# A change to a kernel

A Trainium2 kernel in raw Bass. Each change is traced through the code before it is run; then its result is given, and at the end why.

## The inputs

From the reference program:

~~~python
kernel_name = 'mk_dlrm_tower_d1_rec_r8_b840f8'
~~~

The reference program's inputs, by name, type and shape:

~~~text
dense_ctx: float32 [512, 16]
ids: int32 [512, 27]
tbl_0: float32 [12500, 128]
tbl_1: float32 [125000, 128]
tbl_2: float32 [1250, 128]
tbl_3: float32 [12500, 128]
tbl_4: float32 [12500, 128]
tbl_5: float32 [12500, 128]
tbl_6: float32 [1250, 128]
tbl_7: float32 [1000, 128]
tbl_8: float32 [1000, 128]
tbl_9: float32 [12500, 128]
tbl_10: float32 [1250, 128]
tbl_11: float32 [1250, 128]
tbl_12: float32 [12500, 128]
tbl_13: float32 [1250, 128]
tbl_14: float32 [1000, 128]
tbl_15: float32 [12500, 128]
tbl_16: float32 [1250, 128]
tbl_17: float32 [12500, 128]
tbl_18: float32 [1000, 128]
tbl_19: float32 [1250, 128]
tbl_20: float32 [1250, 128]
tbl_21: float32 [1000, 128]
tbl_22: float32 [1000, 128]
tbl_23: float32 [1250, 128]
tbl_24: float32 [1000, 128]
tbl_25: float32 [1000, 128]
tbl_26: float32 [1000, 128]
W_top1: float32 [3823, 512]
b_top1: float32 [512]
W_top2: float32 [512, 256]
b_top2: float32 [256]
W_top3: float32 [256, 1]
~~~

## The kernel

This version passes the check below. Lines that stand in the diff are not repeated here, as marked.

~~~python
import concourse.bass as bass
from concourse import mybir
from contextlib import ExitStack
P = 128
B, F, D = 512, 27, 128
# ... lines 6 to 38 stand in the diff
HALF = QUAD // 2
# ... lines 40 to 60 stand in the diff
    ctx = ExitStack()
    with ctx:
        def sb(name, shape, dt=fp32):
            return ctx.enter_context(nc.sbuf_tensor(name, shape, dt))
        def bank(name):
            return ctx.enter_context(nc.psum_tensor(name, [P, 512], fp32))
        def sem(name):
            return ctx.enter_context(nc.semaphore(name))
# ... lines 69 to 92 stand in the diff
        ids_float = w_lo[0:GF, HOT0 - 1, :]
# ... lines 94 to 108 stand in the diff
        lookup_copied = sem("lookup_copied")
        const_loaded = sem("const_loaded")
# ... lines 111 to 117 stand in the diff
        hi_ready = sem("hi_ready")
        split_ready = sem("split_ready")
        feature_summed = sem("feature_summed")
        w_loaded = [sem(f"w_loaded{i}") for i in range(W_SLOTS)]
        w_hi_ready = sem("w_hi_ready")
# ... lines 123 to 143 stand in the diff
            return range(*TURNS[n]) if n < len(TURNS) else range(0)
        def split_home(i, of):
            kind, k = SPLITS[i]
            return of[:, W0 + k, :] if kind == "t" else of[:, k, :]
        def raw_home(i):
            return w_raw[:, i % W_SLOTS, :]
        def ones(q):
            b = q % HOT_SLOTS
            return (w_hi, w_lo)[b // 6][:, HOT0 + b % 6, :]
# ... lines 153 to 173 stand in the diff
            def load_w(n):
                if n >= W_SLOTS:
                    sp.wait_ge(w_lo_ready, n - W_SLOTS + 1)
                dst = raw_home(n)
                kind, k = SPLITS[n]
                if kind == "t":
                    half = VC // 2 * D
                    src = tables[GX * GF + k // 2].rearrange("(p c) d -> p (c d)", p=P)[:, k % 2 * half:(k % 2 + 1) * half]
                elif k < F:
                    src = w1_emb[k * D:(k + 1) * D, :]
                elif k < NW:
                    src = w1_rest[(k - F) * P:(k - F + 1) * P, :]
                else:
                    dst = dst.rearrange("p (c n) -> p c n", c=2)
                    src = w2[(k - NW) * 2 * P:(k - NW + 1) * 2 * P, :].rearrange("(c k) n -> k c n", c=2)
# ... lines 189 to 213 stand in the diff
            nc.gpsimd.memset(ident[:], 0.0).then_inc(ident_zeroed, 1)
            pool.wait_ge(ident_zeroed, 1)
            nc.gpsimd.affine_select(out=ident[:], in_=ident[:], compare_op=ALU.not_equal, fill=1.0, base=0,
                                    pattern=[[-1, P]], channel_multiplier=1).then_inc(ident_ready, 1)
            nc.gpsimd.iota(table_row[:], pattern=[[1, VC]], base=0, channel_multiplier=VC,
                           allow_small_or_imprecise_dtypes=True).then_inc(rows_numbered, 1)
            pool.wait_ge(ids_loaded, 16)
            for i, n in enumerate(GATHERS):
                t, g = SEQ[n]
                if i >= ROW_SLOTS:
                    pool.wait_ge(transposed, i - ROW_SLOTS + 1)
                for c in range(GF):
                    f = g * GF + c
                    nc.gpsimd.indirect_dma_start(
                        out=rows[:, i % ROW_SLOTS, c, :], out_offset=None, in_=tables[f][:, :],
                        in_offset=bass.IndirectOffsetOnAxis(ap=idx[:, t, f:f + 1], axis=0),
                    ).then_inc(gathered[i % ROW_SLOTS], 16)
        @block.scalar
# ... lines 232 to 285 stand in the diff
                split_hi(n)
                for w in w_turn(n):
                    if w >= HI_AT_START:
# ... lines 289 to 321 stand in the diff
                                        ALU.subtract).then_inc(w_lo_ready, 1)
# ... lines 323 to 372 stand in the diff
            dve.wait_ge(look_ids_loaded, 16)
            nc.vector.tensor_copy(ids_float, ids_int).then_inc(look_ids_ready, 1)
            dve.wait_ge(rows_numbered, 1)
            for half in range(LO_AT_START):
                for q in range(half * VC // 2, (half + 1) * VC // 2):
                    build_ones(q)
                split_w_lo(half)
            for n in range(N):
                split(n)
                for w in w_turn(n):
                    if w >= LO_AT_START:
# ... lines 384 to 403 stand in the diff
                i = GATHERS.index(n)
                pe.wait_ge(gathered[i % ROW_SLOTS], 16 * GF * (i // ROW_SLOTS + 1))
                if i >= TR_BANKS:
                    pe.wait_ge(split_ready, GATHERS[i - TR_BANKS] + 1)
                for c in range(GF):
                    last = nc.tensor.transpose(tr_ps[i % TR_BANKS][:, c * P:(c + 1) * P], rows[:, i % ROW_SLOTS, c, :], ident[:])
                last.then_inc(transposed, 1)
            def look_up(q, low):
                c, k = divmod(q, VC)
                half, v = 2 * c + k // (VC // 2), slice(k % (VC // 2) * D, (k % (VC // 2) + 1) * D)
                if not low:
                    pe.wait_ge(ones_built, q + 1)
                pe.wait_ge(w_lo_ready if low else w_hi_ready, DONE["t", half])
                if c == 2 and k == 0:
                    pe.wait_ge(lookup_copied, 1)
                mm = nc.tensor.matmul(look_ps[c][:], (w_lo if low else w_hi)[:, W0 + half, v], ones(q),
                                      start=k == 0 and not low, stop=k == VC - 1 and low)
                if low:
# ... lines 422 to 504 stand in the diff
                if n in GATHERS:
                    transpose_group(n)
                for q in range(built(n - 2), built(n - 1)) if n else ():
                    for low in (False, True):
                        look_up(q, low)
# ... lines 510 to 539 stand in the diff
    from concourse.bass_utils import run_bass_kernel_spmd as run
    nc = bacc.Bacc("TRN2", target_bir_lowering=False, num_devices=1, dynamic_dma_scratch_size=SCRATCH)
    arrays = {}
    def dram(name, a):
        arrays[name] = a = np.ascontiguousarray(a)
        return nc.dram_tensor(name, a.shape, mybir.dt.from_np(a.dtype), kind="ExternalInput").ap()
    w1 = np.asarray(inputs["W_top1"])
    emb_rows, pairs = F * D, F * (F - 1) // 2
# ... lines 548 to 557 stand in the diff
        dram("ids_t_dram", np.asarray(inputs["ids"]).T),
        [dram(f"tbl_{f}_dram", inputs[f"tbl_{f}"]) for f in range(GX * GF)]
        + [dram(f"tbl_{f}_dram", np.concatenate([inputs[f"tbl_{f}"], np.zeros((V - len(inputs[f"tbl_{f}"]), D), w1.dtype)]))
           for f in range(GX * GF, F)],
# ... lines 562 to 574 stand in the diff
~~~

## The check

Each version is built for the chip and then run in the instruction-level simulator with its race detector on. The run must end, and the outputs must be finite and agree with the reference within bounds. A version can fail by a data race, a semaphore race, a deadlock, NaN or inf, wrong values, a read of memory that it has not written, or a refusal by the build. The simulator fills memory that was never written with NaN and refuses most reads of bytes that still belong to an earlier tile.

## Change 1, to the kernel above

~~~diff
--- before.py
+++ after.py
@@ -6,33 +6,37 @@
 NDENSE = 16
 H1, H2 = 512, 256
 T = B // P
+U = T // 2
+PB = 2 * P
 GF = 3
 G = F // GF
 ROW_SLOTS = 6
-TR_BANKS = 3
-W_SLOTS = 5
-SPLIT_SLOTS = 6
-SM_SLOTS = 2
+TR_BANKS = 2
+W_SLOTS = 8
+SPLIT_SLOTS = 3
 SCRATCH = 4096
-N = T * G
 GX = G - 1
 VC = 8
 V = VC * P
 CHUNKS = GF * VC
 HOT_SLOTS = 12
-SEQ = ((0, 0), (1, 0), (0, 1), (1, 1), (0, 2), (0, 3), (1, 2), (0, 4), (0, 5), (0, 6), (1, 3), (0, 7), (0, GX),
-       (1, 4), (1, 5), (1, GX), (1, 6), (1, 7))
-SEQ += tuple((t, g) for t in (2, 3) for g in (0, GX, 1, 2, 3, 4, 5, 6, 7))
+ORDER = ((0, 1, 2, 3, 4, 5, GX, 6, 7), (0, 1, 2, 3, 4, 5, 6, GX, 7))
+GROUPS = tuple((u, g) for u in range(U) for g in ORDER[u])
+SEQ = tuple((t, g) for u, g in GROUPS for t in ((None,) if g == GX else (2 * u, 2 * u + 1)))
+N = len(SEQ)
+GROUP_OF = tuple(i for i, (u, g) in enumerate(GROUPS) for _ in range(1 if g == GX else 2))
+END = tuple(max(n for n in range(N) if GROUP_OF[n] == i) for i in range(len(GROUPS)))
 FIRST = tuple(min(n for n in range(N) if SEQ[n][0] == t) for t in range(T))
 LAST = tuple(max(n for n in range(N) if SEQ[n][0] == t) for t in range(T))
 GATHERS = tuple(n for n in range(N) if SEQ[n][1] != GX)
-HELD = 11
+HELD = 6
 FIRST_HALF = 1
-BETWEEN = 3
-BLOCKS = ((0, 11), (11, 18), (18, 23), (23, 27))
-NZ = len(BLOCKS)
-AUX = 1 + NDENSE
-ROW0 = (0, 0, 0, AUX)
+KD = (F - 1) // 2
+NZ = 3
+FR = F // NZ
+PAIRS = FR * KD
+SPARE = P - PAIRS
+DENSE = ((2, PAIRS + 1, 0, SPARE - 1), (1, PAIRS, SPARE - 1, NDENSE - SPARE + 1))
 NW = F + NZ
 NA = NW + 2
 QUAD = 32
@@ -40,21 +44,24 @@
 ETI = P * F + QUAD - F
 W0 = NA - 2 * GF
 HOT0 = W0 - HOT_SLOTS // 2
-SPLITS, TURNS = (), ()
-for n_ in range(NA // 2):
-    more = (("t", 0), ("t", 1), ("w", 0), ("w", 1), ("w", 2), ("t", 2)) if n_ == 0 else (("w", 1 + 2 * n_), ("w", 2 + 2 * n_))
-    more += (("t", 2 + n_ // 2),) if n_ in (2, 4, 6) else ()
+W_ORDER = tuple(g * GF + c for g in ORDER[0] for c in range(GF)) + tuple(range(F, NA))
+HOT_FIRST = min(W_ORDER.index(k) for k in range(HOT0 - 1, NA))
+SPLITS = (("t", 0), ("t", 1), ("w", 0), ("w", 1), ("w", 2), ("t", 2))
+HI_AT_START, LO_AT_START = 5, 2
+TURNS = ((0, len(SPLITS)),)
+for n_ in range(1, (NA - 1) // 2 + 2):
+    more = tuple(("w", k) for k in W_ORDER[1 + 2 * n_:3 + 2 * n_])
+    more += (("t", 3 + n_ // 2),) if n_ in (1, 3, 5) else ()
     TURNS += ((len(SPLITS), len(SPLITS) + len(more)),)
     SPLITS += more
-HI_AT_START, LO_AT_START = 5, 2
 assert sorted(SPLITS) == [("t", i) for i in range(2 * GF)] + [("w", i) for i in range(NA)]
 DONE = {x: i + 1 for i, x in enumerate(SPLITS)}
-assert all(e * (e - a) + r <= P for (a, e), r in zip(BLOCKS, ROW0))
+ALL_SPLIT = len(TURNS) - 1
 def features_summed(n):
-    return min(GF * max(n, min(n + 1, 2)), GF * N - HELD)
+    return min(sum(min(GF, max(0, n - e) + (n > e)) for e in END), GF * len(GROUPS) - HELD)
 def built(n):
     return min(VC + 2 * (n + 1), CHUNKS)
-def build(nc, ids, ids_t, tables, w1_emb, w1_rest, w2, b2, w3, dense_t, scratch, out):
+def build(nc, ids, ids_t, tables, w1_emb, w1_rest, w2, b2_w3, dense_t, scratch, out):
     fp32, fp32r, u32, i32 = mybir.dt.float32, mybir.dt.float32r, mybir.dt.uint32, mybir.dt.int32
     ACT = mybir.ActivationFunctionType
     ALU = mybir.AluOpType
@@ -69,24 +76,23 @@
         idx = sb("idx", [P, T, F], u32)
         ident = sb("ident", [P, P])
         rows = sb("rows", [P, ROW_SLOTS, GF, D])
-        emb_hi = sb("emb_hi", [P, SPLIT_SLOTS, GF, P], fp32r)
-        emb_lo = sb("emb_lo", [P, SPLIT_SLOTS, GF, P], fp32r)
-        emb_sm = sb("emb_sm", [P, SM_SLOTS, ETI])
+        emb_hi = sb("emb_hi", [P, SPLIT_SLOTS, GF, 2, P], fp32r)
+        emb_lo = sb("emb_lo", [P, SPLIT_SLOTS, GF, 2, P], fp32r)
+        emb_sm = sb("emb_sm", [P, 2, ETI])
         w_hi = sb("w_hi", [P, NA, H1], fp32r)
         w_lo = sb("w_lo", [P, NA, H1], fp32r)
         w_raw = sb("w_raw", [P, W_SLOTS, H1])
-        dots = sb("dots", [P, F, QUAD])
-        h1 = w_raw[:, 0, :]
-        z = sb("z", [P, NZ, P])
-        z_hi = sb("z_hi", [P, NZ, P], fp32r)
-        z_lo = sb("z_lo", [P, NZ, P], fp32r)
-        b2_sb = sb("b2_sb", [P, H2])
-        w3_sb = sb("w3_sb", [P, H2])
-        h1t_hi = sb("h1t_hi", [P, H1 // P, P], fp32r)
-        h1t_lo = sb("h1t_lo", [P, H1 // P, P], fp32r)
-        h2 = sb("h2", [P, H2])
-        y = sb("y", [P, T])
-        y_t = w_raw[0:T, 1, 0:P]
+        late = w_raw[:].rearrange("p s n -> p (s n)")
+        h2 = late[:, 0:2 * PB].rearrange("p (m b) -> p m b", m=2)
+        z = late[:, 2 * PB:2 * PB + NZ * PB].rearrange("p (r t b) -> p r t b", r=NZ, t=2)
+        dots = late[:, 4 * H1:4 * H1 + F * QUAD].rearrange("p (g i) -> p g i", g=F)
+        y = late[0:1, 6 * H1:6 * H1 + B]
+        z_hi = sb("z_hi", [P, NZ, 2, P], fp32r)
+        z_lo = sb("z_lo", [P, NZ, 2, P], fp32r)
+        ends = sb("ends", [P, 4])
+        b2_sb, w3_sb = ends[:, 0:2], ends[:, 2:4]
+        h1t_hi = sb("h1t_hi", [P, 2, 2 * PB], fp32r)
+        h1t_lo = sb("h1t_lo", [P, 2, 2 * PB], fp32r)
         looked_up = sb("looked_up", [P, GF, B])
         ids_int = looked_up[0:GF, 0, :].bitcast(i32)
         one_row = w_hi[0:GF, HOT0 - 1, 0:GF * P]
@@ -94,15 +100,15 @@
         table_row = sb("table_row", [P, VC])
         tr_ps = [bank(f"tr_ps{i}") for i in range(TR_BANKS)]
         dot_ps = [bank(f"dot_ps{i}") for i in range(2)]
-        h1_ps = [bank(f"h1_ps{i}") for i in range(2)]
-        h2_ps = bank("h2_ps")
+        h1_ps = [[bank(f"h1_ps{u}{i}") for i in range(2)] for u in range(U)]
+        h2_ps = dot_ps
+        y_ps = dot_ps[0]
         look_ps = (dot_ps[0], dot_ps[1], dot_ps[0])
-        id_ps = (h2_ps, h1_ps[0], h1_ps[1])
+        id_ps = (h1_ps[1][0], h1_ps[1][1], h1_ps[1][0])
         ids_loaded = sem("ids_loaded")
         look_ids_loaded = sem("look_ids_loaded")
         look_ids_ready = sem("look_ids_ready")
         ids_spread = sem("ids_spread")
-        ids_copied = sem("ids_copied")
         rows_numbered = sem("rows_numbered")
         ones_built = sem("ones_built")
         ones_used = sem("ones_used")
@@ -111,7 +117,7 @@
         ident_zeroed = sem("ident_zeroed")
         ident_ready = sem("ident_ready")
         pads_ready = sem("pads_ready")
-        z_zeroed = sem("z_zeroed")
+        z_set = sem("z_set")
         gathered = [sem(f"gathered{i}") for i in range(ROW_SLOTS)]
         transposed = sem("transposed")
         emb_sm_ready = sem("emb_sm_ready")
@@ -123,21 +129,18 @@
         w_lo_ready = sem("w_lo_ready")
         dots_done = sem("dots_done")
         dots_copied = sem("dots_copied")
-        dots_stored = [sem(f"dots_stored{r}") for r in range(NZ)]
+        dots_stored = [sem(f"dots_stored{q}") for q in range(2)]
         dense_loaded = sem("dense_loaded")
-        z_loaded = [sem(f"z_loaded{h}") for h in range(2)]
+        z_loaded = [sem(f"z_loaded{r}") for r in range(NZ)]
         z_hi_ready = sem("z_hi_ready")
         z_ready = sem("z_ready")
         h1_done = sem("h1_done")
-        h1_ready = sem("h1_ready")
-        h1t_done = sem("h1t_done")
         h1t_hi_ready = sem("h1t_hi_ready")
         h1t_ready = sem("h1t_ready")
         h2_done = sem("h2_done")
-        h2_out = sem("h2_out")
+        h2_ready = [sem(f"h2_ready{m}") for m in range(2)]
+        y_done = sem("y_done")
         y_ready = sem("y_ready")
-        y_t_done = sem("y_t_done")
-        y_t_ready = sem("y_t_ready")
         out_stored = sem("out_stored")
         block = ctx.enter_context(nc.Block())
         def w_turn(n):
@@ -153,21 +156,24 @@
         def values(n):
             t, g = SEQ[n]
             if g == GX:
-                return looked_up[:, :, t * P:(t + 1) * P]
+                u = GROUPS[GROUP_OF[n]][0]
+                return looked_up[:, :, u * PB:(u + 1) * PB]
             return tr_ps[GATHERS.index(n) % TR_BANKS][:, 0:GF * P].rearrange("p (f b) -> p f b", f=GF)
-        def h1t_ps(t, h):
-            return dot_ps[h][:, 0:H1 // 2] if t == T - 1 else h2_ps[:, h * H1 // 2:(h + 1) * H1 // 2]
-        def after(n, k):
-            return LAST.index(n - k) if n - k in LAST[:T - 1] else None
-        def store_dots(queue, r):
-            a, e = BLOCKS[r]
-            queue.dma_start(scratch[r], dots[:, a:e, :].rearrange("p g i -> p (g i)")).then_inc(dots_stored[r], 16)
-        def load_block(queue, r):
-            a, e = BLOCKS[r]
-            pairs, w = e * (e - a), (e - a) * QUAD
-            src = bass.AP(tensor=scratch[r].tensor, offset=0, ap=[[QUAD, pairs], [QUAD * w, 4], [1, QUAD]])
-            queue.dma_start(z[ROW0[r]:ROW0[r] + pairs, r, :].rearrange("p (j i) -> p j i", j=4),
-                            src).then_inc(z_loaded[r // 2], 16)
+        def part(n, of):
+            t, g = SEQ[n]
+            slot = of[:, GROUP_OF[n] % SPLIT_SLOTS, :, :, :]
+            return slot.rearrange("p f t b -> p f (t b)") if g == GX else slot[:, :, t % 2, :]
+        def after(n, k, of):
+            return LAST.index(n - k) if n - k in LAST and LAST.index(n - k) in of else None
+        def store_dots(queue, q):
+            v = slice(q * P // 2, (q + 1) * P // 2)
+            queue.dma_start(scratch[v, 0:F * QUAD], dots[v, :, :].rearrange("p g i -> p (g i)")).then_inc(dots_stored[q], 16)
+            queue.dma_start(scratch[v, F * QUAD:], dots[v, 0:KD, :].rearrange("p g i -> p (g i)")).then_inc(dots_stored[q], 16)
+        def load_pairs(queue, t, r, j):
+            w = (F + KD) * QUAD
+            src = bass.AP(tensor=scratch.tensor, offset=(j * QUAD + r * FR) * w + (r * FR + 1) * QUAD,
+                          ap=[[w + QUAD, FR], [QUAD, KD], [1, QUAD]])
+            queue.dma_start(z[0:PAIRS, r, t % 2, j * QUAD:(j + 1) * QUAD], src).then_inc(z_loaded[r], 16)
         @block.sync
         def _(sp):
             sp.dma_start(idx[:], ids.rearrange("(t p) f -> p t f", p=P)).then_inc(ids_loaded, 16)
@@ -189,25 +195,26 @@
                 sp.dma_start(dst, src).then_inc(w_loaded[n % W_SLOTS], 16)
             for n in range(len(SPLITS)):
                 load_w(n)
-            sp.dma_start(b2_sb[:], b2.partition_broadcast(P)).then_inc(const_loaded, 16)
-            sp.dma_start(w3_sb[:], w3.partition_broadcast(P)).then_inc(const_loaded, 16)
-            sp.wait_ge(z_zeroed, 2)
+            sp.dma_start(ends[:], b2_w3).then_inc(const_loaded, 16)
+            sp.wait_ge(z_set, 1)
             for t in range(T):
-                if t > 0:
-                    sp.wait_ge(z_ready, 2 * t)
-                sp.dma_start(z[1:AUX, NZ - 1, :], dense_t[:, t * P:(t + 1) * P]).then_inc(dense_loaded, 16)
+                if t >= 2:
+                    sp.wait_ge(z_ready, NZ * (t - 1))
+                for r, row, first, many in DENSE:
+                    sp.dma_start(z[row:row + many, r, t % 2, :],
+                                 dense_t[first:first + many, t * P:(t + 1) * P]).then_inc(dense_loaded, 16)
                 sp.wait_ge(dots_copied, 2 * (t + 1))
-                if t > 0:
-                    for h in range(2):
-                        sp.wait_ge(z_loaded[h], 32 * t)
-                mine = range(NZ) if t < T - 1 else (0, 2)
-                for r in mine:
-                    store_dots(nc.sync, r)
-                for r in mine:
-                    sp.wait_ge(dots_stored[r], 16 * (t + 1))
-                    load_block(nc.sync, r)
-            sp.wait_ge(y_t_ready, 1)
-            sp.dma_start(out, y_t).then_inc(out_stored, 16)
+                mine = range(2) if t < T - 1 else range(1)
+                for q in mine:
+                    store_dots(nc.sync, q)
+                for q in mine:
+                    sp.wait_ge(dots_stored[q], 32 * (t + 1))
+                for r in range(NZ):
+                    for q in mine:
+                        load_pairs(nc.sync, t, r, 2 * q)
+                        load_pairs(nc.sync, t, r, 2 * q + 1)
+            sp.wait_ge(y_ready, U)
+            sp.dma_start(out, y).then_inc(out_stored, 16)
             sp.wait_ge(out_stored, 16)
         @block.gpsimd
         def _(pool):
@@ -232,54 +239,49 @@
         def _(act):
             def sample_major(n):
                 t, g = SEQ[n]
+                cols = slice(g * GF, (g + 1) * GF)
                 if g == GX:
                     act.wait_ge(lookup_copied, GF)
-                else:
-                    act.wait_ge(transposed, GATHERS.index(n) + 1)
-                if n == FIRST[t] and t >= SM_SLOTS:
-                    act.wait_ge(dots_done, 2 * (t - SM_SLOTS + 1))
-                dst = emb_sm[:, t % SM_SLOTS, 0:P * F].rearrange("p (b f) -> p b f", f=F)[:, :, g * GF:(g + 1) * GF]
+                    for of in range(2):
+                        dst = emb_sm[:, of, 0:P * F].rearrange("p (b f) -> p b f", f=F)[:, :, cols]
+                        src = values(n)[:, :, of * P:(of + 1) * P]
+                        nc.scalar.activation(dst, src.rearrange("p f b -> p b f"), ACT.Copy).then_inc(emb_sm_ready, 1)
+                    return
+                act.wait_ge(transposed, GATHERS.index(n) + 1)
+                if n == FIRST[t] and t >= 2:
+                    act.wait_ge(dots_done, 2 * (t - 1))
+                dst = emb_sm[:, t % 2, 0:P * F].rearrange("p (b f) -> p b f", f=F)[:, :, cols]
                 nc.scalar.activation(dst, values(n).rearrange("p f b -> p b f"), ACT.Copy).then_inc(emb_sm_ready, 1)
             def split_hi(n):
-                if n >= SPLIT_SLOTS:
-                    act.wait_ge(feature_summed, GF * (n - SPLIT_SLOTS + 1))
-                nc.scalar.activation(emb_hi[:, n % SPLIT_SLOTS, :, :], values(n), ACT.Copy).then_inc(hi_ready, 1)
+                if GROUP_OF[n] >= SPLIT_SLOTS:
+                    act.wait_ge(feature_summed, GF * (GROUP_OF[n] - SPLIT_SLOTS + 1))
+                nc.scalar.activation(part(n, emb_hi), values(n), ACT.Copy).then_inc(hi_ready, 1)
             def split_w_hi(i):
                 act.wait_ge(w_loaded[i % W_SLOTS], 16 * (i // W_SLOTS + 1))
-                if SPLITS[i] == ("w", HOT0 - 1):
-                    act.wait_ge(ids_spread, GF)
-                if SPLITS[i] == ("w", HOT0):
+                if SPLITS[i] == ("w", W_ORDER[HOT_FIRST]):
                     act.wait_ge(ones_used, CHUNKS)
                 nc.scalar.activation(split_home(i, w_hi), raw_home(i), ACT.Copy).then_inc(w_hi_ready, 1)
             def copy_lookup(c):
                 act.wait_ge(ones_used, VC * (c + 1))
                 nc.scalar.activation(looked_up[:, c, :], look_ps[c][:], ACT.Copy).then_inc(lookup_copied, 1)
-            def finish_h1(t):
-                act.wait_ge(h1_done, 2 * (t + 1))
-                if t == 0:
-                    act.wait_ge(w_lo_ready, len(SPLITS))
-                if t > 0:
-                    act.wait_ge(h1t_done, 2 * t)
-                for h in range(2):
-                    v = slice(h * H1 // 2, (h + 1) * H1 // 2)
-                    nc.scalar.activation(h1[:, v], h1_ps[t % 2][:, v], ACT.Relu).then_inc(h1_ready, 1)
-            def split_h1t_hi(t):
-                if t > 0:
-                    act.wait_ge(h2_done, t)
-                for h in range(2):
-                    act.wait_ge(h1t_done, 2 * t + h + 1 if t == T - 1 else 2 * (t + 1))
-                    nc.scalar.activation(h1t_hi[:, 2 * h:2 * h + 2, :].rearrange("p c b -> p (c b)"),
-                                         h1t_ps(t, h), ACT.Copy).then_inc(h1t_hi_ready, 1)
+            def split_h1t_hi(u):
+                if u > 0:
+                    act.wait_ge(h2_done, 2 * u)
+                for i in range(2):
+                    act.wait_ge(h1_done, 2 * u + i + 1)
+                    nc.scalar.activation(h1t_hi[:, i, :], h1_ps[u][i][:], ACT.Relu).then_inc(h1t_hi_ready, 1)
+            def finish_h2(u):
+                act.wait_ge(h2_done, 2 * u + 1)
+                if u == 0:
+                    act.wait_ge(const_loaded, 16)
+                else:
+                    act.wait_ge(y_done, u)
+                nc.scalar.activation(h2[:, 0, :], h2_ps[0][:, 0:PB], ACT.Relu, bias=b2_sb[:, 0:1]).then_inc(h2_ready[0], 1)
+            def finish_y(u):
+                act.wait_ge(y_done, u + 1)
+                nc.scalar.activation(y[:, u * PB:(u + 1) * PB], y_ps[0:1, 0:PB], ACT.Copy).then_inc(y_ready, 1)
             nc.scalar.dma_start(ids_int, ids_t[GX * GF:F, :]).then_inc(look_ids_loaded, 16)
-            def copy_ids(c):
-                act.wait_ge(ids_spread, c + 1)
-                nc.scalar.activation(looked_up[:, c, :], id_ps[c][:], ACT.Copy).then_inc(ids_copied, 1)
-            copy_ids(0)
-            split_w_hi(0)
-            split_w_hi(1)
-            copy_ids(1)
-            copy_ids(2)
-            for w in range(2, HI_AT_START):
+            for w in range(HI_AT_START):
                 split_w_hi(w)
             for n in range(N):
                 sample_major(n)
@@ -289,33 +291,28 @@
                         split_w_hi(w)
                 if n in (1, 5, 9):
                     copy_lookup(n // 4)
-                if after(n, 6) is not None:
-                    finish_h1(after(n, 6))
-                if after(n, 7) is not None:
-                    split_h1t_hi(after(n, 7))
+                if n == LAST[1] + 6:
+                    split_h1t_hi(0)
+                if n == LAST[1] + 7:
+                    finish_h2(0)
+                if n == LAST[1] + 8:
+                    finish_y(0)
             act.wait_ge(dots_copied, 2 * T)
-            for h in range(2):
-                act.wait_ge(z_loaded[h], 32 * (T - 1))
             store_dots(nc.scalar, 1)
-            store_dots(nc.scalar, 3)
-            act.wait_ge(z_ready, 2 * (T - 1))
-            for r in (1, 3):
-                act.wait_ge(dots_stored[r], 16 * T)
-                load_block(nc.scalar, r)
-            finish_h1(T - 1)
-            split_h1t_hi(T - 1)
-            act.wait_ge(y_t_done, 1)
-            nc.scalar.activation(y_t, tr_ps[0][0:T, 0:P], ACT.Copy).then_inc(y_t_ready, 1)
+            act.wait_ge(dots_stored[1], 32 * T)
+            for r in range(NZ):
+                load_pairs(nc.scalar, T - 1, r, 2)
+                load_pairs(nc.scalar, T - 1, r, 3)
+            split_h1t_hi(1)
+            finish_h2(1)
+            finish_y(1)
         @block.vector
         def _(dve):
-            nc.vector.memset(z[:], 0.0).then_inc(z_zeroed, 1)
-            dve.wait_ge(z_zeroed, 1)
-            nc.vector.memset(z[0:1, NZ - 1, :], 1.0).then_inc(z_zeroed, 1)
             nc.vector.memset(emb_sm[:, :, P * F:ETI], 0.0).then_inc(pads_ready, 1)
             def split(n):
                 dve.wait_ge(hi_ready, n + 1)
-                nc.vector.tensor_tensor(emb_lo[:, n % SPLIT_SLOTS, :, :], values(n),
-                                        emb_hi[:, n % SPLIT_SLOTS, :, :].bitcast(fp32), ALU.subtract).then_inc(split_ready, 1)
+                nc.vector.tensor_tensor(part(n, emb_lo), values(n), part(n, emb_hi).bitcast(fp32),
+                                        ALU.subtract).then_inc(split_ready, 1)
             def split_w_lo(i):
                 dve.wait_ge(w_hi_ready, i + 1)
                 nc.vector.tensor_tensor(split_home(i, w_lo), raw_home(i), split_home(i, w_hi).bitcast(fp32),
@@ -323,50 +320,46 @@
             def build_ones(q):
                 c, k = divmod(q, VC)
                 if k == 0:
-                    dve.wait_ge(ids_copied, c + 1)
+                    dve.wait_ge(ids_spread, c + 1)
                 if q >= HOT_SLOTS:
                     dve.wait_ge(ones_used, q - HOT_SLOTS + 1)
-                nc.vector.tensor_scalar(out=ones(q), in0=looked_up[:, c, :], scalar1=table_row[:, k:k + 1],
+                nc.vector.tensor_scalar(out=ones(q), in0=id_ps[c][:], scalar1=table_row[:, k:k + 1],
                                         scalar2=None, op0=ALU.is_equal).then_inc(ones_built, 1)
             def copy_dots(t):
                 if t > 0:
-                    for r in range(NZ):
-                        dve.wait_ge(dots_stored[r], 16 * t)
+                    for q in range(2):
+                        dve.wait_ge(dots_stored[q], 32 * t)
                 for h in range(2):
                     dve.wait_ge(dots_done, 2 * t + h + 1)
                     nc.vector.tensor_copy(
                         dots[:, :, h * HALF:(h + 1) * HALF],
                         dot_ps[h][:, 0:HALF * F].rearrange("p (i g) -> p g i", g=F)).then_inc(dots_copied, 1)
-            def split_z(t, h):
-                dve.wait_ge(z_loaded[h], 32 * (t + 1))
-                if h == 1:
-                    dve.wait_ge(dense_loaded, 16 * (t + 1))
-                if t > 0:
-                    dve.wait_ge(h1_done, 2 * t)
-                v = slice(2 * h, 2 * h + 2)
-                nc.vector.tensor_copy(z_hi[:, v, :], z[:, v, :]).then_inc(z_hi_ready, 1)
-                dve.wait_ge(z_hi_ready, 2 * t + h + 1)
-                nc.vector.tensor_tensor(z_lo[:, v, :], z[:, v, :], z_hi[:, v, :].bitcast(fp32),
-                                        ALU.subtract).then_inc(z_ready, 1)
-            def split_h1t_lo(t):
-                if t > 0:
-                    dve.wait_ge(h2_done, t)
-                for h in range(2):
-                    hi = h1t_hi[:, 2 * h:2 * h + 2, :].rearrange("p c b -> p (c b)")
-                    lo = h1t_lo[:, 2 * h:2 * h + 2, :].rearrange("p c b -> p (c b)")
-                    dve.wait_ge(h1t_hi_ready, 2 * t + h + 1 if t == T - 1 else 2 * (t + 1))
-                    nc.vector.tensor_tensor(lo, h1t_ps(t, h), hi.bitcast(fp32),
-                                            ALU.subtract).then_inc(h1t_ready, 1)
-            def finish(t):
-                dve.wait_ge(h2_done, t + 1)
-                if t == 0:
-                    dve.wait_ge(const_loaded, 32)
+            def split_z(t):
+                dve.wait_ge(dense_loaded, 32 * (t + 1))
+                if t >= 2:
+                    dve.wait_ge(h1_done, 2)
+                for r in range(NZ):
+                    dve.wait_ge(z_loaded[r], 64 * (t + 1))
+                    nc.vector.tensor_copy(z_hi[:, r, t % 2, :], z[:, r, t % 2, :]).then_inc(z_hi_ready, 1)
+                    dve.wait_ge(z_hi_ready, NZ * t + r + 1)
+                    nc.vector.tensor_tensor(z_lo[:, r, t % 2, :], z[:, r, t % 2, :],
+                                            z_hi[:, r, t % 2, :].bitcast(fp32), ALU.subtract).then_inc(z_ready, 1)
+            def split_h1t_lo(u):
+                if u > 0:
+                    dve.wait_ge(h2_done, 2 * u)
+                for i in range(2):
+                    dve.wait_ge(h1t_hi_ready, 2 * u + i + 1)
+                    nc.vector.scalar_tensor_tensor(out=h1t_lo[:, i, :], in0=h1_ps[u][i][:], scalar=0.0,
+                                                   in1=h1t_hi[:, i, :].bitcast(fp32), op0=ALU.max,
+                                                   op1=ALU.subtract).then_inc(h1t_ready, 1)
+            def finish_h2(u):
+                dve.wait_ge(h2_done, 2 * u + 2)
+                if u == 0:
+                    dve.wait_ge(const_loaded, 16)
                 else:
-                    dve.wait_ge(y_ready, t)
-                nc.vector.tensor_tensor(h2[:], h2_ps[:, 0:H2], b2_sb[:], ALU.add).then_inc(h2_out, 1)
-                dve.wait_ge(h2_out, t + 1)
-                nc.vector.scalar_tensor_tensor(out=h2[:], in0=h2[:], scalar=0.0, in1=w3_sb[:], op0=ALU.max,
-                                               op1=ALU.mult, accum_out=y[:, t:t + 1]).then_inc(y_ready, 1)
+                    dve.wait_ge(y_done, u)
+                nc.vector.tensor_scalar(out=h2[:, 1, :], in0=h2_ps[1][:, 0:PB], scalar1=b2_sb[:, 1:2], scalar2=0.0,
+                                        op0=ALU.add, op1=ALU.max).then_inc(h2_ready[1], 1)
             dve.wait_ge(ident_ready, 1)
             nc.vector.tensor_copy(one_row.rearrange("k (c m) -> k c m", c=GF),
                                   ident[0:GF, 0:GF].unsqueeze(2).to_broadcast([GF, GF, P])).then_inc(look_ids_ready, 1)
@@ -384,20 +377,22 @@
                         split_w_lo(w)
                 for q in range(built(n - 1), built(n)):
                     build_ones(q)
-                if after(n, 2) is not None:
-                    copy_dots(after(n, 2))
-                if after(n, 5) is not None:
-                    split_z(after(n, 5), 0)
-                    split_z(after(n, 5), 1)
-                if after(n, 7) is not None:
-                    split_h1t_lo(after(n, 7))
-                if after(n, 9) is not None:
-                    finish(after(n, 9))
+                if n == ALL_SPLIT:
+                    dve.wait_ge(w_lo_ready, len(SPLITS))
+                    nc.vector.memset(z, 1.0).then_inc(z_set, 1)
+                if after(n, 1, range(T - 1)) is not None:
+                    copy_dots(after(n, 1, range(T - 1)))
+                if after(n, 4, range(2)) is not None:
+                    split_z(after(n, 4, range(2)))
+                if n == LAST[1] + 6:
+                    split_h1t_lo(0)
+                if n == LAST[1] + 7:
+                    finish_h2(0)
             copy_dots(T - 1)
-            split_z(T - 1, 0)
-            split_z(T - 1, 1)
-            split_h1t_lo(T - 1)
-            finish(T - 1)
+            split_z(T - 2)
+            split_z(T - 1)
+            split_h1t_lo(1)
+            finish_h2(1)
         @block.tensor
         def _(pe):
             def transpose_group(n):
@@ -422,83 +417,91 @@
                     mm.then_inc(ones_used, 1)
             def spread_ids(c):
                 nc.tensor.matmul(id_ps[c][:], one_row[:, c * P:(c + 1) * P], ids_float, start=True, stop=True).then_inc(ids_spread, 1)
-            def product(t, m, hi, lo, w, start, stop):
-                return nc.tensor.matmul(h1_ps[t % 2][:], lo if m == 2 else hi, (w_lo if m == 1 else w_hi)[:, w, :],
-                                        start=start and m == 0, stop=stop and m == 2)
+            def product(u, i, half, m, w, hi, lo, start, stop):
+                q = 2 * i + half
+                return nc.tensor.matmul(h1_ps[u][i][:, half * PB:(half + 1) * PB],
+                                        (w_lo if m == 1 else w_hi)[:, w, q * P:(q + 1) * P], lo if m == 2 else hi,
+                                        start=start and m == 0 and half == 0, stop=stop and m == 2)
             def sum_feature(k):
-                n, c = divmod(k, GF)
-                t, g = SEQ[n]
+                s, c = divmod(k, GF)
+                u, g = GROUPS[s]
                 if c == 0:
-                    pe.wait_ge(split_ready, n + 1)
-                if t == 0:
+                    pe.wait_ge(split_ready, END[s] + 1)
+                if u == 0:
                     pe.wait_ge(w_lo_ready, DONE["w", g * GF + c])
-                if n == FIRST[t] and c == 0 and t > 1:
-                    pe.wait_ge(h1_ready, 2 * (t - 1))
-                for m in range(3):
-                    last = product(t, m, emb_hi[:, n % SPLIT_SLOTS, c, :], emb_lo[:, n % SPLIT_SLOTS, c, :],
-                                   g * GF + c, n == FIRST[t] and c == 0, False)
+                hi = emb_hi[:, s % SPLIT_SLOTS, c, :, :].rearrange("p t b -> p (t b)")
+                lo = emb_lo[:, s % SPLIT_SLOTS, c, :, :].rearrange("p t b -> p (t b)")
+                for i in range(2):
+                    for half in range(2):
+                        for m in range(3):
+                            last = product(u, i, half, m, g * GF + c, hi, lo, c == 0 and g == ORDER[u][0], False)
                 last.then_inc(feature_summed, 1)
             def interact(t, h):
                 if h == 0:
-                    pe.wait_ge(emb_sm_ready, LAST[t] + 1)
+                    pe.wait_ge(emb_sm_ready, LAST[t] + 1 + sum(SEQ[n][1] == GX for n in range(LAST[t])))
                 if t > 0:
                     pe.wait_ge(dots_copied, 2 * (t - 1) + h + 1)
                 else:
                     pe.wait_ge(lookup_copied, GF)
+                if t == 2 and h == 0:
+                    pe.wait_ge(y_ready, 1)
                 for i in range(HALF):
                     for j in range(4):
                         b = (QUAD * j + h * HALF + i) * F
                         last = nc.tensor.matmul(dot_ps[h][QUAD * j:QUAD * (j + 1), i * F:(i + 1) * F],
-                                                emb_sm[:, t % SM_SLOTS, b:b + QUAD], emb_sm[:, t % SM_SLOTS, b:b + F],
+                                                emb_sm[:, t % 2, b:b + QUAD], emb_sm[:, t % 2, b:b + F],
                                                 start=True, stop=True)
                 last.then_inc(dots_done, 1)
-            def sum_pairs_and_dense(t):
-                if t == 0:
+            def sum_pairs_and_dense(u):
+                if u == 0:
                     pe.wait_ge(w_lo_ready, DONE["w", NW - 1])
-                for h in range(2):
-                    pe.wait_ge(z_ready, 2 * t + h + 1)
-                    for r in (2 * h, 2 * h + 1):
-                        for m in range(3):
-                            last = product(t, m, z_hi[:, r, :], z_lo[:, r, :], F + r, False, r == NZ - 1)
+                for i in range(2):
+                    for r in range(NZ):
+                        if i == 0:
+                            pe.wait_ge(z_ready, NZ * (2 * u + 1) + r + 1)
+                        hi = z_hi[:, r, :, :].rearrange("p t b -> p (t b)")
+                        lo = z_lo[:, r, :, :].rearrange("p t b -> p (t b)")
+                        for half in range(2):
+                            for m in range(3):
+                                last = product(u, i, half, m, F + r, hi, lo, False, r == NZ - 1)
                     last.then_inc(h1_done, 1)
-            def transpose_h1(t):
-                if t > 0:
-                    pe.wait_ge(h2_out, t)
-                for h in range(2):
-                    pe.wait_ge(h1_ready, 2 * t + h + 1)
-                    for c in range(2):
-                        q = 2 * h + c
-                        last = nc.tensor.transpose(h1t_ps(t, h)[:, c * P:(c + 1) * P], h1[:, q * P:(q + 1) * P], ident[:])
-                    last.then_inc(h1t_done, 1)
-            def second_layer(t):
-                if t == 0:
+            def second_layer(u):
+                if u == 0:
                     pe.wait_ge(w_lo_ready, len(SPLITS))
-                if t < T - 1:
-                    pe.wait_ge(h1t_ready, 2 * (t + 1))
-                def part(m, c):
-                    v = slice(c % 2 * H2, (c % 2 + 1) * H2)
-                    return nc.tensor.matmul(h2_ps[:, 0:H2], (h1t_lo if m == 2 else h1t_hi)[:, c, :],
-                                            (w_lo if m == 1 else w_hi)[:, NW + c // 2, v],
-                                            start=c == 0 and m == 0, stop=c == H1 // P - 1 and m == 2)
-                for h in range(2):
-                    pe.wait_ge(h1t_hi_ready, 2 * t + h + 1)
-                    for c in (2 * h, 2 * h + 1):
-                        part(0, c)
-                        part(1, c)
-                for h in range(2):
-                    pe.wait_ge(h1t_ready, 2 * t + h + 1)
-                    for c in (2 * h, 2 * h + 1):
-                        last = part(2, c)
-                last.then_inc(h2_done, 1)
+                if u == 0:
+                    pe.wait_ge(dots_copied, 4)
+                def part(c, m, x, start, stop):
+                    v = slice(c % 2 * H2 + m * P, c % 2 * H2 + (m + 1) * P)
+                    h = slice(c % 2 * PB, (c % 2 + 1) * PB)
+                    return nc.tensor.matmul(h2_ps[m][:, 0:PB], (w_lo if x == 1 else w_hi)[:, NW + c // 2, v],
+                                            (h1t_lo if x == 2 else h1t_hi)[:, c // 2, h], start=start, stop=stop)
+                for i in range(2):
+                    pe.wait_ge(h1t_hi_ready, 2 * u + i + 1)
+                    for c in (2 * i, 2 * i + 1):
+                        for m in range(2):
+                            part(c, m, 0, c == 0, False)
+                            part(c, m, 1, False, False)
+                    pe.wait_ge(h1t_ready, 2 * u + i + 1)
+                    for m in range(2):
+                        for c in (2 * i, 2 * i + 1):
+                            last = part(c, m, 2, False, c == 3)
+                        if i == 1:
+                            last.then_inc(h2_done, 1)
+            def third_layer(u):
+                for m in range(2):
+                    pe.wait_ge(h2_ready[m], u + 1)
+                    last = nc.tensor.matmul(y_ps[0:1, 0:PB], w3_sb[:, m:m + 1], h2[:, m, :], start=m == 0, stop=m == 1)
+                last.then_inc(y_done, 1)
             def look_up_half(half):
                 for low in (False, True):
                     for q in range(half * VC // 2, (half + 1) * VC // 2):
                         look_up(q, low)
             pe.wait_ge(look_ids_ready, 2)
-            for c in range(GF):
-                spread_ids(c)
+            spread_ids(0)
+            spread_ids(1)
             look_up_half(0)
             look_up_half(1)
+            spread_ids(2)
             pe.wait_ge(ident_ready, 1)
             summed = 0
             for n in range(N):
@@ -510,30 +513,26 @@
                 for k in range(summed, features_summed(n)):
                     sum_feature(k)
                     summed = k + 1
-                for h in range(2):
-                    if after(n, 1 + h) is not None:
-                        if n == LAST[0] + 1:
-                            pe.wait_ge(pads_ready, 1)
-                        interact(after(n, 1 + h), h)
-                if after(n, 6) is not None:
-                    sum_pairs_and_dense(after(n, 6))
-                if after(n, 7) is not None:
-                    transpose_h1(after(n, 7))
-                if after(n, 8) is not None:
-                    second_layer(after(n, 8))
+                if after(n, 0, range(T - 1)) is not None:
+                    if n == LAST[0]:
+                        pe.wait_ge(pads_ready, 1)
+                    for h in range(2):
+                        interact(after(n, 0, range(T - 1)), h)
+                if n == LAST[1] + 6:
+                    sum_pairs_and_dense(0)
+                if n == LAST[1] + 7:
+                    second_layer(0)
+                if n == LAST[1] + 8:
+                    third_layer(0)
             for k in range(summed, summed + FIRST_HALF):
                 sum_feature(k)
-            interact(T - 1, 0)
-            for k in range(summed + FIRST_HALF, summed + FIRST_HALF + BETWEEN):
+            for h in range(2):
+                interact(T - 1, h)
+            for k in range(summed + FIRST_HALF, GF * len(GROUPS)):
                 sum_feature(k)
-            interact(T - 1, 1)
-            for k in range(summed + FIRST_HALF + BETWEEN, N * GF):
-                sum_feature(k)
-            sum_pairs_and_dense(T - 1)
-            transpose_h1(T - 1)
-            second_layer(T - 1)
-            pe.wait_ge(y_ready, T)
-            nc.tensor.matmul(tr_ps[0][0:T, 0:P], y[:], ident[:], start=True, stop=True).then_inc(y_t_done, 1)
+            sum_pairs_and_dense(1)
+            second_layer(1)
+            third_layer(1)
 def kernel(**inputs):
     import numpy as np
     import concourse.bacc as bacc
@@ -548,10 +547,11 @@
     pair_row = np.full((F, F), -1)
     pair_row[np.triu_indices(F, k=1)] = np.arange(pairs)
     rest = np.full((NZ, P), -1)
-    for r, (a, e) in enumerate(BLOCKS):
-        rest[r, ROW0[r]:ROW0[r] + e * (e - a)] = pair_row[:e, a:e].reshape(-1)
-    rest[NZ - 1, 1:AUX] = pairs + np.arange(NDENSE)
-    rest[NZ - 1, 0] = pairs + NDENSE
+    f, k = np.arange(F)[:, None], np.arange(1, KD + 1)[None, :]
+    rest[:, :PAIRS] = pair_row[np.minimum(f, (f + k) % F), np.maximum(f, (f + k) % F)].reshape(NZ, PAIRS)
+    for r, row, first, many in DENSE:
+        rest[r, row:row + many] = pairs + first + np.arange(many)
+    rest[NZ - 1, PAIRS] = pairs + NDENSE
     below = np.concatenate([w1[emb_rows:], np.asarray(inputs["b_top1"])[None, :], np.zeros((1, H1), w1.dtype)])
     args = [
         dram("ids_dram", np.asarray(inputs["ids"]).view(np.uint32)),
@@ -562,13 +562,12 @@
         dram("w1_emb_dram", w1[:emb_rows]),
         dram("w1_rest_dram", below[rest.reshape(-1)]),
         dram("w2_dram", inputs["W_top2"]),
-        dram("b2_dram", np.asarray(inputs["b_top2"])),
-        dram("w3_dram", np.asarray(inputs["W_top3"]).reshape(H2)),
+        dram("b2_w3_dram", np.concatenate([np.asarray(inputs["b_top2"]).reshape(2, P),
+                                           np.asarray(inputs["W_top3"]).reshape(2, P)]).T),
         dram("dense_t_dram", np.asarray(inputs["dense_ctx"]).T),
-        [nc.dram_tensor(f"scratch{r}_dram", (P, (e - a) * QUAD), mybir.dt.float32, kind="Internal").ap()
-         for r, (a, e) in enumerate(BLOCKS)],
+        nc.dram_tensor("scratch_dram", (P, (F + KD) * QUAD), mybir.dt.float32, kind="Internal").ap(),
     ]
     out = nc.dram_tensor("out_dram", (B, 1), mybir.dt.float32, kind="ExternalOutput").ap()
-    build(nc, *args, out.rearrange("(t p) o -> t (p o)", p=P))
+    build(nc, *args, out.rearrange("b o -> o b"))
     r = run(nc, [arrays], core_ids=[0])
     return r.results[0]["out_dram"]
~~~

### Trace

1. Hunks in order.
- Constants: U=2, PB=256, TR_BANKS 3→2, W_SLOTS 5→8, SPLIT_SLOTS 6→3 pair slots, SEQ from GROUPS, KD=13, NZ=3, PAIRS=117, DENSE.
- W_ORDER, SPLITS, TURNS, ALL_SPLIT, `features_summed`.
- Buffers: `h2`, `z`, `dots`, `y` become views of `w_raw`. Banks: `h1_ps[u][i]`, `h2_ps = dot_ps`, `y_ps = dot_ps[0]`, `id_ps` in `h1_ps[1]`.
- Semaphores: `z_set`, `dots_stored[q]`, `z_loaded[r]`, `h2_ready[m]`, `y_done`; `ids_copied` and the h1 transpose semaphores go.
- Helpers `store_dots`, `load_pairs` around one `scratch`.
- Sync, scalar, vector and tensor bodies rewritten; host arrays reordered.

2. Schedule numbers. u=0 gives n=0..11 for groups 0 to 5, n=12 for GX, 13..16 for groups 6 and 7. u=1 gives 17..30, GX at 31, then 32, 33. N=34, LAST=(15,16,32,33), FIRST=(0,1,17,18), GATHERS has 32 entries. END=(1,3,5,7,9,11,12,14,16,18,...,30,31,33). NA=32, W0=26, HOT0=20. SPLITS has 38 entries, the turns end at index 16, so ALL_SPLIT=16.

3. Space. PSUM: 2+2+4 = 8 banks. SBUF bytes per partition: weights 65536·2, `w_raw` 16384, `idx` 432, `ident` 512, `rows` 9216, emb_hi/lo 18432, `emb_sm` 27688, z_hi/lo 6144, `ends` 16, h1t 8192, `looked_up` 6144, `table_row` 32, total 224264. 229376 less SCRATCH 4096 is 225280. The same sum for the old version is 224648, so the new one is smaller. Fits.

4. Does `spread_ids(2)` overwrite ids still read in `h1_ps[1][0]`? PE first runs `look_up_half(0)` and `(1)`, each with `pe.wait_ge(ones_built, q + 1)` up to q=7, so all reads of `id_ps[0]` have ended. `one_row` is in w_hi slot 19. HOT_FIRST is index 18, weight 24, the first weight in any slot ≥19, and it waits `ones_used, CHUNKS`. PE's lookups 22 and 23 come at n=8, the same turn as that ACT split (indices 17, 18 at n=8), and DVE builds 22, 23 at n=7. No cycle; closed.

5. Views of `w_raw`: h2 columns 0..511, z 512..1279, dots 2048..2911, y 3072..3583; disjoint. DVE at n=16 does `dve.wait_ge(w_lo_ready, len(SPLITS))` before `memset(z, 1.0)` and before `copy_dots(0)` at n=16. y and h2 follow PE's `second_layer`, which waits for the same count. Closed.

6. emb slots: group s waits `feature_summed` 3(s-2). For s=8 (n=15) group 5 ends at 11 and is fully summed at PE n=13. `emb_sm_ready` for t=0: 15+1+1=17, and ACT gives 16 entries plus one extra for GX. For t=2: 32+1+2=35, right. Closed.

7. Shared dot banks: `second_layer(0)` waits `dots_copied, 4`; `third_layer` m=0 waits `h2_ready[0]`, after ACT has read `dot_ps[0]`; `interact(2, 0)` waits `y_ready, 1`; `dot_ps[1]` was released by `h2_ready[1]`. The h1 sums start only at half 0, m 0 of the first feature. The Trainium skill's page on PSUM says that start clears the bank's bits, and half 1 then overwrites and accumulates. The dot banks and the starts are closed.

8. Pair layout: row f, columns f+1..f+13, last 39 < F+KD=40, filled by the second store. 9·13=117 partitions, which matches `rest`. The source has shape [9,13,32] and the destination [117,32], with equal element counts; whether the builder accepts this is not shown.

9. `scratch` reuse. The old sync loop held `sp.wait_ge(z_loaded[h], 32 * t)` before storing, and the old scalar tail held `act.wait_ge(z_loaded[h], 32 * (T - 1))`. Both are gone. Does something else order the loads of t before the stores of t+1?
- t=1: sync issues 12 loads of t=0, then dense loads, then `sp.wait_ge(dots_copied, 4)`, then `store_dots`. The `z_ready` wait needs t≥2. `dots_copied` 4 comes from `copy_dots(1)` at DVE n=17, whose waits are `dots_stored` ≥32 and `dots_done`. The consumer of `z_loaded`, `split_z(0)`, runs at n=19, later. No completion of the t=0 loads is observed before their source is overwritten.
- t=2: `copy_dots(2)` is at n=33, after `split_z(1)` at n=20, so this one is ordered.
- t=3: DVE runs `copy_dots(T - 1)` and only then `split_z(T - 2)`. Sync's `z_ready` wait is NZ·2=6, covering t=1 only. ACT waits `dots_copied, 2 * T`, then `store_dots(nc.scalar, 1)` writes scratch rows 64..127, which sync's t=2 loads with j=2,3 read.

10. Can queue order save step 9? The Trainium skill's DMA page states that nothing orders DMAs across the 16 engines and that only the completion semaphore does. The t=1 case is on one queue, and a queue-level model could let it by. The t=3 case crosses from the sync queue to the scalar queue, so even that model gives no order. The suspicion stands: write after read on DRAM `scratch`.

11. Related counts. `dense_loaded` for t=0 and t=1 (32 each) are both issued with no wait between, and `split_z(0)` waits for 32; t=1's increments can help to meet it. `z_loaded[r]` ≥64 in `split_z(0)` can likewise mix in t=1's loads, and ≥192 in `split_z(2)` can mix in t=3's, from scalar too. These semaphore hazards are real, but their waits stand at n=19 and after `copy_dots(3)`. The conflicting stores can be released by the copies before them.

12. z destinations: dense t=2 waits `z_ready` 3, t=3 waits 6; `z_hi` reuse waits `h1_done, 2`. ACT's t=3 loads into parity 1 follow `dots_copied` 8, itself after `split_z(1)`. Closed.

13. Ranking: the unordered overwrite of `scratch` exists on every schedule, at t=1 and surely at t=3 across queues. The semaphore mix is met at waits that come after it in DVE order. A shape refusal in the build is possible but rests on unseen behaviour. The forecast is a data race on `scratch`, with a semaphore race as the nearest alternative.

Verdict before the run: it fails with a data race (chance of passing: 12 in 100).

### Result

The version failed with a data race.

~~~text
RaceCondition: Single-core race (core 0)
WRITE(scratch_dram) without proper synchronization with prior op READ(scratch_dram) that updates z_loaded0 to 16, but this WRITE only waited on z_loaded0 >= 0. Both are SDMA packets (numbered per (queue, engine) ring, over the whole run, in the order their producers registered them): prior is packets on HWDGE queue of SP (qSPDynamicHW) engines 0,1,2,3,4,5,6,7,8 (#46 on engine 0); current is packets on HWDGE queue of SP (qSPDynamicHW) engines 0,1,2,3,4,5,6,7,8,9,10,11,12,13,14,15 (#60 on engine 0): the two DMAs spray these bytes over their engines differently (or the simulator does not know whi [cut]
Prior Instruction I-132 :  SP DMACopy wait:S[dots_stored1]>=32 out=[dt.float32@w_raw_set+512:[[4096, 117], [1, 1], [1, 32]]] in=[dt.float32@scratch_dram_set+32:[[1312, 9], [32, 13], [1, 32]]] queue=qSPDynamicHW mode=Copy oob_is_err=True cce_op=AluOpType.bypass single_packet=False ant_dge_precooked=False  update:S[z_loaded0]+=16
Current Instruction I-147 :  SP DMACopy wait:S[dots_copied]>=4 out=[dt.float32@scratch_dram_set:[[1280, 64], [1, 864]]] in=[dt.float32@w_raw_set+2048:[[4096, 64], [1, 864]]] queue=qSPDynamicHW mode=Copy oob_is_err=True cce_op=AluOpType.bypass single_packet=False ant_dge_precooked=False  update:S[dots_stored0]+=16
~~~

## Why change 1 failed

Another version passed the same check. Against the failing version:

~~~diff
--- before.py
+++ after.py
@@ -130,7 +130,7 @@
         dots_done = sem("dots_done")
         dots_copied = sem("dots_copied")
         dots_stored = [sem(f"dots_stored{q}") for q in range(2)]
-        dense_loaded = sem("dense_loaded")
+        dense_loaded = [sem(f"dense_loaded{i}") for i in range(2)]
         z_loaded = [sem(f"z_loaded{r}") for r in range(NZ)]
         z_hi_ready = sem("z_hi_ready")
         z_ready = sem("z_ready")
@@ -202,8 +202,11 @@
                     sp.wait_ge(z_ready, NZ * (t - 1))
                 for r, row, first, many in DENSE:
                     sp.dma_start(z[row:row + many, r, t % 2, :],
-                                 dense_t[first:first + many, t * P:(t + 1) * P]).then_inc(dense_loaded, 16)
+                                 dense_t[first:first + many, t * P:(t + 1) * P]).then_inc(dense_loaded[t % 2], 16)
                 sp.wait_ge(dots_copied, 2 * (t + 1))
+                if t > 0:
+                    for r in range(NZ):
+                        sp.wait_ge(z_loaded[r], 64 * t)
                 mine = range(2) if t < T - 1 else range(1)
                 for q in mine:
                     store_dots(nc.sync, q)
@@ -298,6 +301,8 @@
                 if n == LAST[1] + 8:
                     finish_y(0)
             act.wait_ge(dots_copied, 2 * T)
+            for r in range(NZ):
+                act.wait_ge(z_loaded[r], 64 * (T - 1))
             store_dots(nc.scalar, 1)
             act.wait_ge(dots_stored[1], 32 * T)
             for r in range(NZ):
@@ -335,7 +340,7 @@
                         dots[:, :, h * HALF:(h + 1) * HALF],
                         dot_ps[h][:, 0:HALF * F].rearrange("p (i g) -> p g i", g=F)).then_inc(dots_copied, 1)
             def split_z(t):
-                dve.wait_ge(dense_loaded, 32 * (t + 1))
+                dve.wait_ge(dense_loaded[t % 2], 32 * (t // 2 + 1))
                 if t >= 2:
                     dve.wait_ge(h1_done, 2)
                 for r in range(NZ):
@@ -421,7 +426,7 @@
                 q = 2 * i + half
                 return nc.tensor.matmul(h1_ps[u][i][:, half * PB:(half + 1) * PB],
                                         (w_lo if m == 1 else w_hi)[:, w, q * P:(q + 1) * P], lo if m == 2 else hi,
-                                        start=start and m == 0 and half == 0, stop=stop and m == 2)
+                                        start=start and m == 0 and half == 0, stop=stop and m == 2 and half == 1)
             def sum_feature(k):
                 s, c = divmod(k, GF)
                 u, g = GROUPS[s]
~~~

The message names the pair: I-132, the first load of `t=0` (`z_loaded0` to 16), reads `scratch_dram`, and I-147, a store waiting only for `dots_copied>=4`, overwrites it. After its twelve `load_pairs`, sync meets only the next `dma_start` calls and `sp.wait_ge(dots_copied, 4)`. `copy_dots(1)`, at DVE n=17, releases that wait, while `split_z(0)`, the first wait on `z_loaded`, stands at n=19. So the store can start with `t=0` loads still reading. The kernel before the change had `sp.wait_ge(z_loaded[h], 32 * t)` ahead of its stores, and the change dropped it.

Sharing the SP queue does not help. The load uses 9 engines and the store 16, which agrees with the Trainium skill's page on DMA: the largest k dividing 9 and 117 is 9, and 64 partitions give 16. The deciding rule is that page's: nothing orders DMAs across engines, only the full completion count does.

The repair waits `sp.wait_ge(z_loaded[r], 64 * t)` before the stores and `act.wait_ge(z_loaded[r], 64 * (T - 1))` before the scalar store. That cures the hazard, because every earlier load has finished reading. A chip could also load later pairs into an earlier `z`, so it is exposed too (not run).

The trace in hindsight. The forecast was right. Step 9 decided it, with the very loads and store of the message.

Step 11 is false in "both issued with no wait between": `sp.wait_ge(dots_copied, 2)` and the `dots_stored` waits stand between, though none covers `dense_loaded`. Step 9 is false in "covering t=1 only": `z_ready` 6 covers t=0 and t=1.

The result settles two doubts: step 8's operand shape was built (9, 13, 32 into 117 rows), and step 10's same-queue case is not let by. Step 9's cross-queue t=3 case was not run.

The passing version lacks step 11's mixing: dense increments go to `dense_loaded[t % 2]`, with `z_ready` 3 before the t=2 reuse, and the new `z_loaded` waits precede the next loads.

To carry over. When a rewrite reuses a DRAM scratch buffer in each round, check that each store is ordered, directly or through other waits, after the completion of every earlier load of the bytes it overwrites, unless the load's packets for those bytes stand earlier in the same rings; a wait on the stores' source data whose producer had not itself waited for those loads, or a shared queue over whose engines the two DMAs spread the bytes differently, does not give that order.
